# A change to a kernel

A Trainium2 kernel in raw Bass. Each change is traced through the code before it is run; then its result is given, and at the end why.

## The inputs

From the reference program:

~~~python
kernel_name = 'mk_xattn_ffn_d1_seqx_r4_57d4df'
~~~

The reference program's inputs, by name, type and shape:

~~~text
x: float32 [16, 112, 256]
ctx_1024: float32 [16, 375, 256]
mask_BxS2_ik0: int32 [16, 375]
L0_xattn_Wq: float32 [256, 256]
L0_xattn_bq: float32 [256]
L0_xattn_Wk: float32 [256, 256]
L0_xattn_bk: float32 [256]
L0_xattn_Wv: float32 [256, 256]
L0_xattn_bv: float32 [256]
L0_xattn_Wo: float32 [256, 256]
L0_xattn_bo: float32 [256]
L0_ffn_router_w: float32 [256, 8]
L0_ffn_w1: float32 [8, 256, 512]
L0_ffn_w2: float32 [8, 512, 256]
~~~

## The kernel

This version passes the check below. Parts that the changes do not touch are left out, as marked.

~~~python
from contextlib import ExitStack
import concourse.bass as bass
from concourse import mybir
F32 = mybir.dt.float32
F32R = mybir.dt.float32r
I32 = mybir.dt.int32
ALU = mybir.AluOpType
ACT = mybir.ActivationFunctionType
AX = mybir.AxisListType
P = 128
B, S, D = 16, 112, 256
C = 375
# ... lines 13 to 15 left out
KD = D // P
# ... lines 17 to 21 left out
T = B * S
NT = T // P
GB = 4
NG = B // GB
SG = GB * S
TG = 2 * P
# ... lines 28 to 34 stand in the diff
NEG_HI = -1000079360.0
NEG_LO = NEG - NEG_HI
LN_EPS = 1e-5
GATE_EPS = 1e-9
# ... lines 39 to 49 left out
class Batch:
    def __init__(self, i, off):
        self.i, self.off = i, off
        self.par, self.turn, self.n = off % 2, i + off // 2, 2 * i + off
        self.ring, self.lap = off % RINGS, off // RINGS
    def after(self, k):
        return Batch(self.i, self.off + k)
def xattn_moe_kernel(nc, x_rows, x_tiles, ctx_t, mask, wq_t, wk_t, wv_t, wo_t, bq, bk, bv, bo,
                     router_w, w1, w2, out):
    ctx = ExitStack()
    with ctx:
        def sem(name):
            return ctx.enter_context(nc.semaphore(name))
        base = (nc.sbuf_base + 63) // 64 * 64
        cursor = {"at": base, "top": base}
        def sb(name, shape, dt=F32):
            size = 4
            for n in shape[1:]:
                size *= n
            off = cursor["at"]
            cursor["at"] += (size + 63) // 64 * 64
            cursor["top"] = max(cursor["top"], cursor["at"])
            return nc.alloc_sbuf_tensor_at(name, shape, dt, offset=off)
        ident = sb("ident", [P, P])
        th = sb("attn_t_hi", [P, KD, T], F32R)
        tl = sb("attn_t_lo", [P, KD, T], F32R)
        wh = sb("attn_w_hi", [P, 4, KD, D], F32R)
        wl = sb("attn_w_lo", [P, 4, KD, D], F32R)
# ... lines 78 to 80 left out
        bo_b = sb("bo_b", [P, D])
        bq_c = sb("bq_c", [P, KD])
        bk_c = sb("bk_c", [P, KD])
        bv_c = sb("bv_c", [P, KD])
        stats = sb("stats", [P, B, 6])
        moments = sb("moments", [P, B, 2])
        std = sb("std", [P, B])
# ... lines 88 to 97 stand in the diff
        shared = cursor["at"]
        xh = [sb(f"x_t_hi{p}", [P, KD, SG], F32R) for p in range(2)]
        xl = [sb(f"x_t_lo{p}", [P, KD, SG], F32R) for p in range(2)]
        q_end = cursor["at"]
        def expert_buffers(p):
            return (sb(f"w1_hi{p}", [P, KD, F], F32R), sb(f"w1_lo{p}", [P, KD, F], F32R),
                    sb(f"w2_hi{p}", [P, KF, D], F32R), sb(f"w2_lo{p}", [P, KF, D], F32R))
        cursor["at"] = shared
        expert_even = expert_buffers(0)
        cursor["at"] = max(q_end, cursor["at"])
        attn_start = cursor["at"]
# ... lines 109 to 137 left out
        queries_end, cursor["at"] = cursor["at"], xr_at
        ks.append(sb(f"k_stack{RINGS - 1}", [P, HALF, CP], F32R))
        qs.append(sb(f"q_stack{RINGS - 1}", [P, HALF, 2 * S], F32R))
        assert cursor["at"] <= xr_at + 4 * (B * D + KD * SG), "the last ring lies where x and the first q_hi were"
        cursor["at"] = queries_end
        cursor["at"] = attn_start
        x2 = sb("x2", [P, NT, D])
        assert cursor["at"] <= attn_start + 6 * KD * CP * 4, "x2 lies where the context's parts were"
        hidden_at = cursor["at"]
        hf = [sb(f"h_f32{p}", [P, KF, TG]) for p in range(2)]
        hh = [sb(f"h_hi{p}", [P, KF, TG], F32R) for p in range(2)]
        hl = [sb(f"h_lo{p}", [P, KF, TG], F32R) for p in range(2)]
        hidden_end, cursor["at"] = cursor["at"], hidden_at
        is_place = sb("is_place", [P, TOP, NT, P], F32R)
        is_its_block = sb("is_its_block", [P, TOP, NT, NB])
        block_token = sb("block_token", [P, TOP, NT, NB], F32R)
        assert cursor["at"] <= hidden_end, "the lists are made where the hidden rows come"
# ... lines 155 to 160 stand in the diff
        gates = [sb(f"gate{n}", [P, NT, E]) for n in range(7)]
        chosen = sb("chosen_experts", [P, TOP, NT, E])
        of_chosen = sb("of_chosen", [P, TOP, NT, E])
        both = sb("both_experts", [P, NT + 1, E], F32R)
        gcol = [sb(f"gate_col{n}", [P, NT]) for n in range(4)]
        place = sb("place", [P, TOP, NT])
        place_i = sb("place_i", [P, TOP, NT], I32)
        block_i = sb("block_of_i", [P, TOP, NT], I32)
        block_of = sb("block_of", [P, TOP, NT])
        in_block = sb("in_block", [P, TOP, NT])
        weight = sb("weight", [P, TOP, NT])
        weight_hi = sb("weight_hi", [P, TOP, NT], F32R)
        weight_lo = sb("weight_lo", [P, TOP, NT], F32R)
# ... lines 174 to 179 stand in the diff
        st2 = sb("stats2", [P, NT, 6])
        mo2 = sb("moments2", [P, NT, 2])
        rph = sb("router_padded_hi", [P, KD, P], F32R)
        rpl = sb("router_padded_lo", [P, KD, P], F32R)
        logits_t = [sb(f"logits_t{p}", [E, TG]) for p in range(2)]
        zeros = sb("zeros", [P, D])
        ones = sb("ones", [P, P], F32R)
        earlier = sb("earlier", [P, P], F32R)
        block_start = sb("block_start", [P, E, T // TG])
        rows_below = sb("rows_below", [P, E, E])
        step_no = sb("step_no", [1, STEPS, E])
        is_block = sb("is_block", [P, E, T // TG])
# ... lines 192 to 195 left out
        passed = sb("passed", [1, STEPS, E])
        step_expert = sb("step_expert", [1, STEPS])
        expert_of = sb("expert_of_step", [1, STEPS], I32)
        w_raw = w_raw0, (sb("w1_raw1", [P, KD, F]), sb("w2_raw1", [P, KF, D]))
        w1h, w1l, w2h, w2l = zip(expert_even, expert_buffers(1))
        assert cursor["top"] <= nc.sbuf_usable_end, (cursor, nc.sbuf_usable_end)
        ps = ctx.enter_context(nc.psum_tensor("ps", [P, 8, 512], F32))
        mask_scratch = nc.dram_tensor("mask_scratch", [B, 4, CP], F32).ap()
# ... lines 204 to 210 stand in the diff
        q_stacked = [sem(f"q_stacked{p}") for p in range(RINGS)]
        mx_stacked = [sem(f"mx_stacked{p}") for p in range(RINGS)]
        q_written = [sem(f"q_written{p}") for p in range(2)]
        bias_in, vo_bias_in, xr_first_in, xr_rest_in, x2_in, rw_in = (sem(n) for n in (
            "bias_in", "vo_bias_in", "xr_first_in", "xr_rest_in", "x2_in", "rw_in"))
        zeros_set, const_set, ident_set, filled = (sem(n) for n in (
            "zeros_set", "const_set", "ident_set", "filled"))
        wh_ready, wl_ready, rw_ready = (sem(n) for n in (
            "wh_ready", "wl_ready", "rw_ready"))
        ch_ready, cl_ready = (sem(n) for n in ("ch_ready", "cl_ready"))
        keep_in = [sem(f"keep_in{p}") for p in range(2)]
        mask_in, mask_pad, masked_set, mask_rows_ready, mask_written = (sem(n) for n in (
            "mask_in", "mask_pad", "masked_set", "mask_rows_ready", "mask_written"))
        kproj_done, kf_ready, kh_ready, kl_ready = (sem(n) for n in (
            "kproj_done", "kf_ready", "kh_ready", "kl_ready"))
        vproj_done, vx_ready = (sem(n) for n in (
            "vproj_done", "vx_ready"))
        smax_done, max_read, maxt_done, mx_ready = (sem(n) for n in (
            "smax_done", "max_read", "maxt_done", "mx_ready"))
        st_done, pf_ready, pv_done = (sem(n) for n in (
            "st_done", "pf_ready", "pv_done"))
        ot_ready, ott_done, rsum_ready, an_ready, at_done = (sem(n) for n in (
            "ot_ready", "ott_done", "rsum_ready", "an_ready", "at_done"))
        th_ready, tl_ready = (sem(n) for n in (
            "th_ready", "tl_ready"))
        stats_ready, mom_ready, std_ready, rstd_ready, xn_ready = (sem(n) for n in (
            "stats_ready", "mom_ready", "std_ready", "rstd_ready", "xn_ready"))
        xt_done, xh_ready, xl_ready = (sem(n) for n in (
            "xt_done", "xh_ready", "xl_ready"))
        qproj_done, qf_ready, qh_ready, ql_ready = (sem(n) for n in (
            "qproj_done", "qf_ready", "qh_ready", "ql_ready"))
        xb_ready, oproj_done, resid_added, chain_step, xn2_ready = (sem(n) for n in (
            "xb_ready", "oproj_done", "resid_added", "chain_step", "xn2_ready"))
        ft_done, fh_ready, fl_ready, route_done = (sem(n) for n in (
            "ft_done", "fh_ready", "fl_ready", "route_done"))
        pads_set, padded, lt_ready, logits_done = (sem(n) for n in (
            "pads_set", "padded", "lt_ready", "logits_done"))
        logits_read, shifted_ready, gate_exp = (sem(n) for n in (
            "logits_read", "shifted_ready", "gate_exp"))
        h_done, hf_ready, hh_ready, hl_ready, w1h_ready, w1l_ready, w2h_ready, w2l_ready = (sem(n) for n in (
# ... lines 251 to 265 stand in the diff
        block = ctx.enter_context(nc.Block())
        def early(b, n):
            return isinstance(b.n, int) and b.n < n
        def has(b):
            return not isinstance(b.n, int) or 0 <= b.n < B
        def is_step(t):
            return not isinstance(t.n, int) or 0 <= t.n < STEPS
        @block.sync
        def _(sp):
            def load_ctx(b):
                if not early(b, 2):
                    sp.wait_ge(ch_ready, b.n - 1)
                    sp.wait_ge(cl_ready, b.n - 1)
                for k in range(KD):
                    sp.dma_start(c_raw[b.par][:, k, 0:C], ctx_t[k, :, bass.ds(b.n, 1), :]
                                 .rearrange("p a n -> p (a n)")).then_inc(ctx_in[b.par], 16)
            def load_keep(b):
                if not early(b, 2):
                    sp.wait_ge(kf_ready, KD * (b.n - 1))
                sp.dma_start(keep[b.par][:, :], keep_scratch[bass.ds(b.n, 1), :].to_broadcast([P, CP]))\
                    .then_inc(keep_in[b.par], 16)
            def stack_queries(b):
# ... lines 288 to 291 left out
                for a in range(2):
                    row = PARTS * DK * a
                    sp.dma_start(qs[b.ring][row:row + PARTS * DK, :, S * a:S * (a + 1)].bitcast(F32),
                                 q_scratch[a, :, :, S * b.n:S * (b.n + 1)]
                                 .rearrange("c (d q) n -> (c d) q n", q=HALF)).then_inc(q_stacked[b.ring], 16)
                sp.dma_start(ks[b.ring][R_MASK:ROWS, :, :].bitcast(F32),
                             mask_scratch[b.n:b.n + 1, :, :].rearrange("a p n -> p a n")
                             .to_broadcast([4, HALF, CP])).then_inc(q_stacked[b.ring], 16)
            def stack_keys(b):
                for c, src in enumerate((kh, kh, kl)):
                    if c != 1:
                        sp.wait_ge((kh_ready, kl_ready)[c // 2], b.n + 1)
                    for a in range(2):
                        row = DK * (PARTS * a + c)
                        sp.dma_start(ks[b.ring][row:row + DK, :, :].bitcast(F32), src[:, a, :].bitcast(F32))\
                            .then_inc(k_stacked[b.ring], 16)
            def stack_max(b):
                for r in range(2):
                    sp.wait_ge(mx_ready, 2 * b.n + r + 1)
                    sp.dma_start(qs[b.ring][R_MAX + r:R_MAX + r + 1, :, :].bitcast(F32)
                                 .rearrange("p q (a n) -> p (q a) n", a=2), mx[:, r, :].bitcast(F32))\
                        .then_inc(mx_stacked[b.ring], 16)
            def turn(b):
# ... lines 315 to 323 left out
            def load_rows(group, done):
                sp.dma_start(xr[:, group, :], x_rows[group].rearrange("b s d -> s b d")).then_inc(done, 16)
# ... lines 326 to 354 left out
            sp.dma_start(bo_b[:, :], bo.to_broadcast([P, D])).then_inc(vo_bias_in, 16)
# ... lines 356 to 373 left out
                sp.wait_ge(q_written[p], 96 * NG // 2)
            for b in range(B):
                turn(Batch(0, b))
# ... lines 377 to 393 stand in the diff
                if not early(t, 2):
                    sp.wait_ge(low_ready, t.n - 1)
                sp.dma_start(w_raw[t.par][part][:, :, :], w[bass.ds(e, 1), :, :, :].rearrange("a k p n -> p (a k) n"))\
                    .then_inc(arrived[t.par], 16)
# ... lines 398 to 401 left out
            def step(t):
                if is_step(t.after(2)):
                    load_w1(t.after(2))
                if is_step(t.after(1)):
                    load_w2(t.after(1))
            zeroth = Batch(0, 0)
            load_w1(zeroth)
            load_w2(zeroth)
# ... lines 410 to 418 stand in the diff
            for p in range(2):
                last = pool.memset(c_raw[p][:, :, C:CP], 0.0)
            last.then_inc(zeros_set, 1)
# ... lines 422 to 424 left out
            pool.affine_select(out=ident[:, :], in_=ident[:, :], compare_op=ALU.not_equal, fill=1.0, base=0,
                               pattern=[[-1, P]], channel_multiplier=1).then_inc(ident_set, 1)
            pool.wait_ge(ident_set, 2)
            def ctx_low(b):
                pool.wait_ge(ch_ready, b.n + 1)
                pool.tensor_tensor(cl[b.par][:, :, :], c_raw[b.par][:, :, :], ch[b.par][:, :, :].bitcast(F32),
                                   ALU.subtract).then_inc(cl_ready, 1)
            def key_low(b):
                pool.wait_ge(kh_ready, b.n + 1)
                if not early(b, 1):
                    before = b.after(-1)
                    pool.wait_ge(k_stacked[before.ring], 96 * (before.lap + 1))
                pool.tensor_tensor(kl[:, :, :], kf[:, :, :], kh[:, :, :].bitcast(F32), ALU.subtract)\
                    .then_inc(kl_ready, 1)
            def mask_rows():
                pool.wait_ge(mask_in, 16)
                pool.wait_ge(mask_pad, 1)
                pool.tensor_scalar(masked[:, :], m_all[:, :], 0.0, None, ALU.is_equal).then_inc(masked_set, 1)
# ... lines 443 to 478 left out
            query_low(3)
            for p in range(2):
                pool.wait_ge(q_written[p], 96 * NG // 2)
# ... lines 482 to 490 stand in the diff
            def turn(b):
                if has(b.after(2)):
                    key_low(b.after(2))
                if has(b.after(3)):
                    ctx_low(b.after(3))
            for b in range(B + 1):
                turn(Batch(0, b))
# ... lines 498 to 502 left out
            pool.memset(zeros[:, :], 0.0).then_inc(tri_set, 1)
            pool.wait_ge(tri_set, 1)
            pool.affine_select(out=earlier[:, :], in_=ones[:, :].bitcast(F32), compare_op=ALU.is_gt, fill=0.0, base=0,
                               pattern=[[1, P]], channel_multiplier=-1).then_inc(tri_set, 1)
            pool.wait_ge(x2_in, 16)
            pool.wait_ge(vo_bias_in, 16)
            for g in range(NTG):
                pair = slice(2 * g, 2 * g + 2)
# ... lines 511 to 542 stand in the diff
                act.wait_ge(aw_in[n], 16)
                act.copy(wh[:, n, :, :], wraw[n]).then_inc(wh_ready, 1)
            def ctx_high(b):
                act.wait_ge(ctx_in[b.par], 32 * (b.turn + 1))
                if early(b, 2):
# ... lines 548 to 550 left out
                act.copy(ch[b.par][:, :, :], c_raw[b.par][:, :, :]).then_inc(ch_ready, 1)
            def key_high(b):
                act.wait_ge(kf_ready, 2 * (b.n + 1))
                if not early(b, 1):
                    before = b.after(-1)
                    act.wait_ge(k_stacked[before.ring], 96 * (before.lap + 1))
                act.copy(kh[:, :, :], kf[:, :, :]).then_inc(kh_ready, 1)
            def values(b, last):
                v = vx[b.par][:, :, :, 0:DK]
# ... lines 560 to 630 left out
            def turn(b):
# ... lines 632 to 666 left out
            def w1_high(t):
                act.wait_ge(w1_in[t.par], 16 * (t.turn + 1))
                if not early(t, 2):
                    act.wait_ge(h_done, t.n - 1)
                act.copy(w1h[t.par][:, :, :], w_raw[t.par][0][:, :, :]).then_inc(w1h_ready, 1)
            def silu(t):
                act.wait_ge(h_done, t.n + 1)
                if not early(t, 2):
                    act.wait_ge(hl_ready, t.n - 1)
                    act.wait_ge(y_done, t.n - 1)
                src = ps[:, 2 * t.par:2 * t.par + 2, :].rearrange("p a (b n) -> p (a b) n", b=2)
                act.activation(hf[t.par][:, :, :], src, ACT.Silu).then_inc(hf_ready, 1)
                act.activation(hh[t.par][:, :, :], src, ACT.Silu).then_inc(hh_ready, 1)
            def w2_high(t):
                act.wait_ge(w2_in[t.par], 16 * (t.turn + 1))
                if not early(t, 2):
                    act.wait_ge(y_done, t.n - 1)
                act.copy(w2h[t.par][:, :, :], w_raw[t.par][1][:, :, :]).then_inc(w2h_ready, 1)
            def step(t):
                if is_step(t.after(1)):
                    w1_high(t.after(1))
                    rows_high(t.after(1))
                if is_step(t):
                    silu(t)
                    w2_high(t)
            def copy_logits_t(g):
# ... lines 693 to 695 left out
                act.copy(logits_t[g % 2][:, :], ps[0:E, BK_LT, 0:TG]).then_inc(lt_ready, 1)
            for g in range(NTG):
                flat_high(g)
                if g >= 1:
                    copy_logits_t(g - 1)
            copy_logits_t(NTG - 1)
            act.wait_ge(shifted_ready, 1)
# ... lines 703 to 708 stand in the diff
                dve.wait_ge(wh_ready, n + 1)
                dve.tensor_tensor(wl[:, n, :, :], wraw[n], wh[:, n, :, :].bitcast(F32), ALU.subtract)\
                    .then_inc(wl_ready, 1)
            def keys(b, t):
                if t == 0:
                    dve.wait_ge(keep_in[b.par], 16 * (b.turn + 1))
                    if not early(b, 1):
                        dve.wait_ge(kl_ready, b.n)
                dve.wait_ge(kproj_done, 2 * b.n + t + 1)
                dve.scalar_tensor_tensor(out=kf[:, t, :], in0=ps[:, BK_KV + t, 0:CP], scalar=bk_c[:, t:t + 1],
                                         in1=keep[b.par][:, :], op0=ALU.add, op1=ALU.mult).then_inc(kf_ready, 1)
            def attn_low(b):
                dve.wait_ge(th_ready, KD * (b.n + 1))
                for k in range(KD):
                    col = slice(S * b.n, S * (b.n + 1))
                    dve.scalar_tensor_tensor(out=tl[:, k, col], in0=ps[:, BK_AT, S * k:S * (k + 1)],
                                             scalar=bv_c[:, k:k + 1], in1=th[:, k, col].bitcast(F32),
                                             op0=ALU.add, op1=ALU.subtract).then_inc(tl_ready, 1)
# ... lines 727 to 733 left out
            def max_rows(b):
                dve.wait_ge(maxt_done, b.n + 1)
                if not early(b, 1):
                    before = b.after(-1)
                    dve.wait_ge(mx_stacked[before.ring], 32 * (before.lap + 1))
# ... lines 739 to 742 left out
            def normalise(b):
# ... lines 744 to 750 left out
                dve.tensor_tensor(ah[:, :].rearrange("p (a q d) -> p q a d", a=2, q=HALF), o[:, :, :, 0:DK],
                                  rsum[:, :].rearrange("p (q a b) -> p q a b", a=2, b=1)
                                  .to_broadcast([S, HALF, 2, DK]), ALU.mult).then_inc(an_ready, 1)
# ... lines 754 to 765 left out
            def normalise_x(g):
# ... lines 767 to 770 left out
                for b in range(GB * g, GB * (g + 1)):
                    dve.tensor_scalar(xr[:, b, :], xr[:, b, :], moments[0:S, b, 0:1], rstd[0:S, b:b + 1],
                                      ALU.subtract, ALU.mult).then_inc(xn_ready, 1)
# ... lines 774 to 777 left out
            def queries(g):
                for t in range(KD):
# ... lines 780 to 782 left out
                    dve.tensor_scalar(qf[:, t, :], ps[:, (2, BK_OUT)[t], 0:SG], bq_c[:, t:t + 1], DK ** -0.5,
                                      ALU.add, ALU.mult).then_inc(qf_ready, 1)
# ... lines 785 to 818 left out
            def turn(b):
# ... lines 820 to 835 left out
            def step(ins):
                n_steps[0] += 1
                ins.then_inc(chain_step, 1)
                dve.wait_ge(chain_step, n_steps[0])
            def residual(g):
                dve.wait_ge(oproj_done, g + 1)
                dve.wait_ge(xb_ready, g + 1)
                dve.tensor_tensor(x2[:, 2 * g:2 * g + 2, :], ps[:, g, :].rearrange("p (n d) -> p n d", n=2),
                                  x2[:, 2 * g:2 * g + 2, :], ALU.add).then_inc(resid_added, 1)
                if g >= 1:
                    row_stats(g - 1)
            def row_stats(g):
                dve.wait_ge(resid_added, g + 1)
# ... lines 849 to 887 left out
            def find_first():
                dve.wait_ge(logits_done, NTG)
# ... lines 890 to 907 left out
            def place_rows():
# ... lines 909 to 913 left out
                step(dve.tensor_tensor(blocks_to[:, :, :], blocks[:, :].rearrange("p (a e) -> p a e", a=1)
                                       .to_broadcast([P, E, E]), rows_below[:, :, :], ALU.mult))
                step(dve.tensor_reduce(first_row[:, :], blocks_to[:, :, :], AX.X, ALU.add))
                step(dve.tensor_tensor(t0[:, :, :], ps[:, BK_RANK, 0:NT * E].rearrange("p (n e) -> p n e", n=NT),
                                       first_row[:, :].rearrange("p (a e) -> p a e", a=1).to_broadcast([P, NT, E]),
                                       ALU.add))
                step(dve.tensor_tensor(of_chosen[:, :, :, :], each_choice(t0), chosen[:, :, :, :], ALU.mult))
                step(dve.tensor_reduce(place[:, :, :], of_chosen[:, :, :, :], AX.X, ALU.add))
# ... lines 922 to 924 left out
                step(dve.scalar_tensor_tensor(out=in_block[:, :, :], in0=block_of[:, :, :], scalar=-float(P),
                                              in1=place[:, :, :], op0=ALU.mult, op1=ALU.add))
            def by_block(src):
                return src[:, :, :].rearrange("p c (n a) -> p c n a", a=1).to_broadcast([P, TOP, NT, NB])
            def token_blocks():
                dve.wait_ge(numbers_set, 2)
                step(dve.tensor_tensor(is_its_block[:, :, :, :], by_block(block_of),
# ... lines 932 to 938 stand in the diff
                dve.tensor_tensor(is_place[:, c, tiles, :],
# ... lines 940 to 955 stand in the diff
                step(dve.tensor_copy(row_weight_lo[:, :], ps[:, BK_WEIGHT, NB:2 * NB]))
                step(dve.tensor_tensor(row_weight[:, :], ps[:, BK_WEIGHT, 0:NB], row_weight_lo[:, :], ALU.add))
            def plan_steps():
                step(dve.scalar_tensor_tensor(out=block_end[:, :], in0=first_row[:, :], scalar=1.0 / TG, in1=blocks[:, :],
                                              op0=ALU.mult, op1=ALU.add))
                step(dve.tensor_tensor(passed[:, :, :], block_end[0:1, :].rearrange("p (a e) -> p a e", a=1)
                                       .to_broadcast([1, STEPS, E]), step_no[:, :, :], ALU.is_le))
                step(dve.tensor_reduce(step_expert[:, :], passed[:, :, :], AX.X, ALU.add))
                step(dve.tensor_scalar(step_expert[:, :], step_expert[:, :], float(E - 1), None, ALU.min))
                dve.tensor_copy(expert_of[:, :], step_expert[:, :]).then_inc(table_ready, 1)
            def weigh():
                dve.wait_ge(gate_exp, 1)
                step(dve.tensor_reduce(c0[:, :], expd[:, :, :], AX.X, ALU.add))
                step(dve.reciprocal(c1[:, :], c0[:, :]))
                step(dve.tensor_tensor(t0[:, :, :], expd[:, :, :], wide2(c1), ALU.mult))
                step(dve.tensor_tensor(t1[:, :, :], t0[:, :, :], both[:, 0:NT, :].bitcast(F32), ALU.mult))
                step(dve.tensor_reduce(c2[:, :], t1[:, :, :], AX.X, ALU.add))
# ... lines 973 to 975 left out
                step(dve.tensor_tensor(of_chosen[:, :, :, :], each_choice(cw), chosen[:, :, :, :], ALU.mult))
                step(dve.tensor_reduce(weight[:, :, :], of_chosen[:, :, :, :], AX.X, ALU.add))
                step(dve.tensor_copy(weight_hi[:, :, :], weight[:, :, :]))
                step(dve.tensor_tensor(weight_lo[:, :, :], weight[:, :, :], weight_hi[:, :, :].bitcast(F32), ALU.subtract))
            def rows_low(t):
                dve.wait_ge(rh_ready, t.n + 1)
                dve.tensor_tensor(fl[t.par][:, :, :], ps[:, BK_T + t.par, :].rearrange("p (k n) -> p k n", k=KD),
                                  fh[t.par][:, :, :].bitcast(F32), ALU.subtract).then_inc(rl_ready, 1)
            def split_low(t, raw, high, low, ready, done):
                dve.wait_ge(ready, t.n + 1)
                dve.tensor_tensor(low[t.par][:, :, :], raw[:, :, :], high[t.par][:, :, :].bitcast(F32),
                                  ALU.subtract).then_inc(done, 1)
            def h_low(t):
                dve.wait_ge(hh_ready, t.n + 1)
                dve.tensor_tensor(hl[t.par][:, :, :], hf[t.par][:, :, :], hh[t.par][:, :, :].bitcast(F32),
                                  ALU.subtract).then_inc(hl_ready, 1)
            def weigh_y(t):
                if early(t, 1):
# ... lines 994 to 1000 stand in the diff
            def expert_step(t):
                after = t.after(1)
                if is_step(after):
                    split_low(after, w_raw[after.par][0], w1h, w1l, w1h_ready, w1l_ready)
# ... lines 1005 to 1007 left out
                if is_step(t):
                    h_low(t)
                    split_low(t, w_raw[t.par][1], w2h, w2l, w2h_ready, w2l_ready)
            for b in range(T // TG):
                dve.memset(block_start[:, :, b:b + 1], float(TG * b))
            for e in range(E):
                if e:
                    dve.memset(rows_below[:, e, 0:e], float(TG))
                dve.memset(rows_below[:, e, e:E], 0.0)
            for n in range(STEPS):
# ... lines 1018 to 1029 left out
            for g in range(NTG):
                flat_low(g)
                if g + 2 < NTG:
# ... lines 1033 to 1041 left out
            places_in_block(1, 0)
            places_in_block(1, 1)
            weight_blocks(0)
            list_tokens()
# ... lines 1046 to 1051 stand in the diff
                for n, (lhs, rhs) in enumerate(terms):
                    last = pe.matmul(o, lhs, rhs, start=n == 0, stop=n == len(terms) - 1)
                return last
            def project_keys(b, t):
                if t == 0:
                    pe.wait_ge(ch_ready, b.n + 1)
                    pe.wait_ge(cl_ready, b.n + 1)
                    if early(b, 4):
# ... lines 1060 to 1063 left out
                elif not early(b, 4):
                    pe.wait_ge(an_ready, b.n - 3)
                m = slice(t * P, (t + 1) * P)
                product(ps[:, BK_KV + t, 0:CP],
                        [(w[:, 0, k, m], c[b.par][:, k, :]) for k in range(KD)
# ... lines 1069 to 1083 left out
            def head_scores(b, turns):
                for s in turns:
                    if s == 0:
                        pe.wait_ge(q_stacked[b.ring], 48 * (b.lap + 1))
                        pe.wait_ge(k_stacked[b.ring], 96 * (b.lap + 1))
# ... lines 1089 to 1095 left out
                    pe.matmul(ps[0:S, BK_MAX + a, 0:CP], qs[b.ring][0:R_MAX, q, S * a:S * (a + 1)],
                              ks[b.ring][0:R_MAX, q, :], start=True, stop=True).then_inc(smax_done, 1)
# ... lines 1098 to 1100 left out
            def quad_scores(b, j):
                if j == 0:
                    pe.wait_ge(mx_stacked[b.ring], 32 * (b.lap + 1))
# ... lines 1104 to 1139 left out
            def turn(b):
# ... lines 1141 to 1147 left out
                def outputs(of, j):
# ... lines 1149 to 1262 left out
            def rank():
# ... lines 1264 to 1268 left out
                for n in range(NT):
                    last = pe.matmul(ps[:, BK_RANK, (n + 1) * E:wide].rearrange("p (n e) -> p n e", e=E), ones[:, :],
                                     both[:, n:n + 1, :].to_broadcast([P, NT - n, E]), start=False, stop=n == NT - 1)
                last.then_inc(ranked, 1)
            def list_rows():
                pe.wait_ge(token_blocks_ready, 1)
                tiles = [(c, n) for c in range(TOP) for n in range(NT)]
                for c, n in tiles:
                    if n % HALF_NT == 0:
                        pe.wait_ge(places_ready, TOP * c + n // HALF_NT + 1)
# ... lines 1279 to 1286 stand in the diff
                last.then_inc(weights_listed, 1)
            def rows_transpose(t):
                pe.wait_ge(rows_in[t.ring], 32 * (t.lap + 1))
                if not early(t, 2):
                    pe.wait_ge(rl_ready, t.n - 1)
                for k in range(KD):
                    for a in range(2):
                        last = pe.transpose(ps[:, BK_T + t.par, TG * k + P * a:TG * k + P * (a + 1)],
                                            rows[t.ring][:, a, k * P:(k + 1) * P], ident[:, :])
                last.then_inc(rt_done, 1)
            def hidden(t):
                pe.wait_ge(rl_ready, t.n + 1)
                pe.wait_ge(w1l_ready, t.n + 1)
                if not early(t, 2):
                    pe.wait_ge(hh_ready, t.n - 1)
                for f in range(KF):
                    c = slice(f * P, (f + 1) * P)
                    last = product(ps[:, 2 * t.par + f // 2, TG * (f % 2):TG * (f % 2 + 1)],
# ... lines 1305 to 1307 left out
            def expert_out(t):
                pe.wait_ge(hl_ready, t.n + 1)
                pe.wait_ge(w2l_ready, t.n + 1)
                if not early(t, 2):
                    pe.wait_ge(y_copied, 2 * (t.n - 1))
# ... lines 1313 to 1317 left out
                last.then_inc(y_done, 1)
            def step(t):
                if is_step(t):
                    hidden(t)
                if is_step(t.after(1)):
                    rows_transpose(t.after(1))
                if is_step(t.after(-1)):
                    expert_out(t.after(-1))
# ... lines 1326 to 1381 left out
~~~

## The check

Each version is built for the chip and then run in the instruction-level simulator with its race detector on. The run must end, and the outputs must be finite and agree with the reference within bounds. A version can fail by a data race, a semaphore race, a deadlock, NaN or inf, wrong values, a read of memory that it has not written, or a refusal by the build. The simulator fills memory that was never written with NaN and refuses most reads of bytes that still belong to an earlier tile.

## Change 1, to the kernel above

~~~diff
--- before.py
+++ after.py
@@ -28,7 +28,7 @@
 NTG = T // TG
 TOP = 2
 STEPS = T * TOP // TG + E - 1
-TP = T + TG
+TP = TOP * T + TG
 NB = 2 * STEPS
 HALF_NT = NT // 2
 NEG = -1.0e9
@@ -88,10 +88,11 @@
         rstd = sb("rstd", [P, B])
         pos = sb("gate_pos", [P, NT, E])
         eps_c = sb("eps_c", [P, 1])
-        numbers_i = sb("numbers_i", [P, P + 2 * NB + NT], I32)
-        numbers = sb("numbers", [P, P + 2 * NB + NT])
+        numbers_i = sb("numbers_i", [P, P + 3 * NB + TOP * NT], I32)
+        numbers = sb("numbers", [P, P + 3 * NB + TOP * NT])
         place_no, block_no = numbers[:, 0:P], numbers[:, P:P + NB]
-        token_no, spare_no = numbers[:, P + NB:P + NB + NT], numbers[:, P + NB + NT:P + 2 * NB + NT]
+        spare_no, spare_y_no = numbers[:, P + NB:P + 2 * NB], numbers[:, P + 2 * NB:P + 3 * NB]
+        token_no = numbers[:, P + 3 * NB:P + 3 * NB + TOP * NT]
         w_raw0 = sb("w1_raw0", [P, KD, F]), sb("w2_raw0", [P, KF, D])
         wraw = [w_raw0[0][:, 0:2, 0:256], w_raw0[0][:, 0:2, 256:512],
                 w_raw0[1][:, 0:2, :], w_raw0[1][:, 2:4, :]]
@@ -155,6 +156,10 @@
         cursor["at"] = hidden_end
         fh = [sb(f"flat_t_hi{p}", [P, KD, TG], F32R) for p in range(2)]
         fl = [sb(f"flat_t_lo{p}", [P, KD, TG], F32R) for p in range(2)]
+        flat_end, cursor["at"] = cursor["at"], hidden_at
+        chosen_y = sb("chosen_y", [P, NTG, TOP, 2, D])
+        assert cursor["at"] <= flat_end, "the tokens' outputs come where the hidden rows were"
+        cursor["at"] = flat_end
         rows = [sb(f"rows{p}", [P, 2, D]) for p in range(RINGS)]
         yo = [sb(f"y_out{p}", [P, 2, D]) for p in range(2)]
         xn2 = sb("xn2", [P, NT, D])
@@ -174,6 +179,8 @@
         block_weight = sb("block_weight", [P, TOP, NT, 2, NB], F32R)
         spare = sb("spare", [P, NB])
         token_i = sb("token_of_row", [P, NB], I32)
+        spare_y = sb("spare_y", [P, NB])
+        y_row_i = sb("y_row_of_row", [P, NB], I32)
         row_weight = sb("weight_of_row", [P, NB])
         row_weight_lo = sb("weight_lo_of_row", [P, NB])
         nw = [sb(f"newton{n}", [P, NT]) for n in range(4)]
@@ -204,7 +211,7 @@
         keep_scratch = nc.dram_tensor("keep_scratch", [B, CP], F32).ap()
         q_scratch = nc.dram_tensor("q_scratch", [KD, PARTS, P, T], F32).ap()
         xn_rows = nc.dram_tensor("xn_rows", [TP, D], F32).ap()
-        total = nc.dram_tensor("total", [TP, D], F32).ap()
+        y_rows = nc.dram_tensor("y_rows", [TOP * T + STEPS * TG, D], F32).ap()
         aw_in = [sem(f"aw_in{n}") for n in range(4)]
         ctx_in = [sem(f"ctx_in{p}") for p in range(2)]
         k_stacked = [sem(f"k_stacked{p}") for p in range(RINGS)]
@@ -251,15 +258,17 @@
             "h_done", "hf_ready", "hh_ready", "hl_ready", "w1h_ready", "w1l_ready", "w2h_ready", "w2l_ready"))
         consts_set, tri_set, both_ready, ranked, table_ready = (sem(n) for n in (
             "consts_set", "tri_set", "both_ready", "ranked", "table_ready"))
-        numbers_set, xn_written, total_written = (sem(n) for n in (
-            "numbers_set", "xn_written", "total_written"))
+        numbers_set, xn_written = (sem(n) for n in (
+            "numbers_set", "xn_written"))
         token_blocks_ready, weight_blocks_ready, places_ready = (sem(n) for n in (
             "token_blocks_ready", "weight_blocks_ready", "places_ready"))
         tokens_listed, weights_listed, list_ready = (sem(n) for n in (
             "tokens_listed", "weights_listed", "list_ready"))
         rt_done, rh_ready, rl_ready = (sem(n) for n in ("rt_done", "rh_ready", "rl_ready"))
-        y_done, y_copied, y_added, out_written = (sem(n) for n in (
-            "y_done", "y_copied", "y_added", "out_written"))
+        y_done, y_copied, pair_added, out_written = (sem(n) for n in (
+            "y_done", "y_copied", "pair_added", "out_written"))
+        y_stored = [sem(f"y_stored{p}") for p in range(2)]
+        chosen_in = [sem(f"chosen_in{g}") for g in range(NTG)]
         rows_in = [sem(f"rows_in{p}") for p in range(RINGS)]
         w1_in = [sem(f"w1_in{p}") for p in range(2)]
         w2_in = [sem(f"w2_in{p}") for p in range(2)]
@@ -377,17 +386,14 @@
             sp.wait_ge(vproj_done, 2 * B)
             sp.dma_start(x2[:, :, :], x_tiles.rearrange("n p d -> p n d")).then_inc(x2_in, 16)
             sp.wait_ge(tri_set, 1)
-            for rows_of, done in ((xn_rows, xn_written), (total, total_written)):
-                sp.dma_start(rows_of[T:TP, :].rearrange("(p n) d -> p n d", n=2),
-                             zeros[:, :].rearrange("p (a d) -> p a d", a=1).to_broadcast([P, 2, D])).then_inc(done, 16)
-            def token_rows(rows_of, g):
-                return rows_of[g * TG:(g + 1) * TG, :].rearrange("(n p) d -> p n d", p=P)
-            for g in range(NTG):
-                sp.wait_ge(resid_added, g + 1)
-                sp.dma_start(token_rows(total, g), x2[:, 2 * g:2 * g + 2, :]).then_inc(total_written, 16)
+            sp.dma_start(xn_rows[TOP * T:TP, :].rearrange("(p n) d -> p n d", n=2),
+                         zeros[:, :].rearrange("p (a d) -> p a d", a=1).to_broadcast([P, 2, D])).then_inc(xn_written, 16)
+            def pair_rows(rows_of, c, g):
+                return rows_of[c * T + g * TG:c * T + (g + 1) * TG, :].rearrange("(n p) d -> p n d", p=P)
             for g in range(NTG):
                 sp.wait_ge(xn2_ready, g + 1)
-                sp.dma_start(token_rows(xn_rows, g), xn2[:, 2 * g:2 * g + 2, :]).then_inc(xn_written, 16)
+                for c in range(TOP):
+                    sp.dma_start(pair_rows(xn_rows, c, g), xn2[:, 2 * g:2 * g + 2, :]).then_inc(xn_written, 16)
             sp.wait_ge(table_ready, 1)
             def load_w(t, part, w, low_ready, arrived):
                 e = sp.value_load(expert_of[0:1, t.n:t.n + 1], min_val=0, max_val=E - 1)
@@ -410,9 +416,12 @@
             load_w1(zeroth.after(1))
             for n in range(STEPS - 1):
                 step(Batch(0, n))
-            sp.wait_ge(y_added, 16 * 2 * STEPS)
-            sp.dma_start(out, total[0:T, :].rearrange("(n p) d -> n p d", p=P)).then_inc(out_written, 16)
-            sp.wait_ge(out_written, 16)
+            for p in range(2):
+                sp.wait_ge(y_stored[p], 32 * ((STEPS + 1 - p) // 2))
+            for g in range(NTG):
+                for c in range(TOP):
+                    sp.dma_start(chosen_y[:, g, c, :, :], pair_rows(y_rows, c, g)).then_inc(chosen_in[g], 16)
+            sp.wait_ge(out_written, 16 * NTG)
         @block.gpsimd
         def _(pool):
             pool.memset(m_all[:, C:CP], 0).then_inc(mask_pad, 1)
@@ -482,9 +491,9 @@
             fill(range(6, N_FILLS))
             pool.iota(numbers_i[:, 0:P], pattern=[[1, P]], base=0, channel_multiplier=0)
             pool.iota(numbers_i[:, P:P + NB], pattern=[[1, NB]], base=0, channel_multiplier=0)
-            pool.iota(numbers_i[:, P + NB:P + NB + NT], pattern=[[P, NT]], base=1, channel_multiplier=1)
-            pool.iota(numbers_i[:, P + NB + NT:P + 2 * NB + NT], pattern=[[0, STEPS], [P, 2]], base=T + 1,
-                      channel_multiplier=1)\
+            pool.iota(numbers_i[:, P + NB:P + 2 * NB], pattern=[[0, STEPS], [P, 2]], base=TOP * T + 1, channel_multiplier=1)
+            pool.iota(numbers_i[:, P + 2 * NB:P + 3 * NB], pattern=[[P, NB]], base=TOP * T + 1, channel_multiplier=1)
+            pool.iota(numbers_i[:, P + 3 * NB:P + 3 * NB + TOP * NT], pattern=[[P, TOP * NT]], base=1, channel_multiplier=1)\
                 .then_inc(numbers_set, 1)
             pool.wait_ge(numbers_set, 1)
             pool.tensor_copy(numbers[:, :], numbers_i[:, :]).then_inc(numbers_set, 1)
@@ -511,32 +520,29 @@
                 pool.tensor_tensor(x2[:, pair, :], x2[:, pair, :],
                                    bo_b[:, :].rearrange("p (a n) -> p a n", a=1).to_broadcast([P, 2, D]),
                                    ALU.add).then_inc(xb_ready, 1)
-            def token_of(t, a):
-                return bass.IndirectOffsetOnAxis(ap=token_i[:, 2 * t.n + a:2 * t.n + a + 1], axis=0)
+            def row_of(list_i, t, a):
+                return bass.IndirectOffsetOnAxis(ap=list_i[:, 2 * t.n + a:2 * t.n + a + 1], axis=0)
             def gather_rows(t):
                 if early(t, 1):
-                    pool.wait_ge(xn_written, 16 * (NTG + 1))
+                    pool.wait_ge(xn_written, 16 * (TOP * NTG + 1))
                     pool.wait_ge(list_ready, 1)
                 if not early(t, RINGS):
                     pool.wait_ge(rt_done, t.n - RINGS + 1)
                 for a in range(2):
-                    pool.indirect_dma_start(rows[t.ring][:, a, :], None, xn_rows, token_of(t, a))\
+                    pool.indirect_dma_start(rows[t.ring][:, a, :], None, xn_rows, row_of(token_i, t, a))\
                         .then_inc(rows_in[t.ring], 16)
-            def add_rows(t):
+            def store_rows(t):
                 pool.wait_ge(y_copied, 2 * (t.n + 1))
                 if early(t, 1):
-                    pool.wait_ge(total_written, 16 * (NTG + 1))
-                else:
-                    pool.wait_ge(y_added, 16 * 2 * t.n)
+                    pool.wait_ge(list_ready, 2)
                 for a in range(2):
-                    pool.indirect_dma_start(total, token_of(t, a), yo[t.par][:, a, :], None, compute_op=ALU.add)\
-                        .then_inc(y_added, 16)
+                    pool.indirect_dma_start(y_rows, row_of(y_row_i, t, a), yo[t.par][:, a, :], None).then_inc(y_stored[t.par], 16)
             for n in range(-RINGS, STEPS + 1):
                 t = Batch(0, n)
                 if is_step(t.after(RINGS)):
                     gather_rows(t.after(RINGS))
                 if is_step(t.after(-1)):
-                    add_rows(t.after(-1))
+                    store_rows(t.after(-1))
         @block.scalar
         def _(act):
             def attn_weight(n):
@@ -703,6 +709,10 @@
             act.activation(gates[2][:, :, :], gates[1][:, :, :], ACT.Exp).then_inc(gate_exp, 1)
             for n in range(-1, STEPS):
                 step(Batch(0, n))
+            for g in range(NTG):
+                act.wait_ge(pair_added, TOP * (g + 1))
+                act.dma_start(out[2 * g:2 * g + 2].rearrange("n p d -> p n d"), x2[:, 2 * g:2 * g + 2, :])\
+                    .then_inc(out_written, 16)
         @block.vector
         def _(dve):
             def attn_weight_low(n):
@@ -932,7 +942,7 @@
                                        block_no.rearrange("p (c n a) -> p c n a", c=1, n=1)
                                        .to_broadcast([P, TOP, NT, NB]), ALU.is_equal))
                 dve.tensor_tensor(block_token[:, :, :, :], is_its_block[:, :, :, :],
-                                  token_no.rearrange("p (c n a) -> p c n a", c=1, a=1)
+                                  token_no.rearrange("p (c n a) -> p c n a", c=TOP, a=1)
                                   .to_broadcast([P, TOP, NT, NB]), ALU.mult).then_inc(token_blocks_ready, 1)
             def places_in_block(c, half):
                 tiles = slice(HALF_NT * half, HALF_NT * (half + 1))
@@ -940,16 +950,21 @@
                                   in_block[:, c, tiles].rearrange("p (n a) -> p n a", a=1).to_broadcast([P, HALF_NT, P]),
                                   place_no.rearrange("p (n a) -> p n a", n=1).to_broadcast([P, HALF_NT, P]),
                                   ALU.is_equal).then_inc(places_ready, 1)
-            def weight_blocks(part):
-                dve.tensor_tensor(block_weight[:, :, :, part, :], is_its_block[:, :, :, :],
-                                  by_block((weight_hi, weight_lo)[part]).bitcast(F32), ALU.mult)\
-                    .then_inc(weight_blocks_ready, 1)
+            def weight_blocks(c):
+                for part, w in enumerate((weight_hi, weight_lo)):
+                    dve.tensor_tensor(block_weight[:, c, :, part, :], is_its_block[:, c, :, :],
+                                      w[:, c, :].rearrange("p (n a) -> p n a", a=1).to_broadcast([P, NT, NB]).bitcast(F32),
+                                      ALU.mult).then_inc(weight_blocks_ready, 1)
             def list_tokens():
                 dve.wait_ge(tokens_listed, 1)
                 listed = ps[:, BK_TOKEN, 0:NB]
                 step(dve.scalar_tensor_tensor(out=spare[:, :], in0=listed, scalar=0.0, in1=spare_no,
                                               op0=ALU.is_equal, op1=ALU.mult))
                 dve.scalar_tensor_tensor(out=token_i[:, :], in0=listed, scalar=-1.0, in1=spare[:, :],
+                                         op0=ALU.add, op1=ALU.add).then_inc(list_ready, 1)
+                step(dve.scalar_tensor_tensor(out=spare_y[:, :], in0=listed, scalar=0.0, in1=spare_y_no,
+                                              op0=ALU.is_equal, op1=ALU.mult))
+                dve.scalar_tensor_tensor(out=y_row_i[:, :], in0=listed, scalar=-1.0, in1=spare_y[:, :],
                                          op0=ALU.add, op1=ALU.add).then_inc(list_ready, 1)
             def list_weights():
                 dve.wait_ge(weights_listed, 1)
@@ -994,7 +1009,7 @@
                     list_weights()
                 dve.wait_ge(y_done, t.n + 1)
                 if not early(t, 2):
-                    dve.wait_ge(y_added, 16 * 2 * (t.n - 1))
+                    dve.wait_ge(y_stored[t.par], 32 * t.turn)
                 for a in range(2):
                     dve.tensor_scalar(yo[t.par][:, a, :], ps[:, BK_Y + t.par, D * a:D * (a + 1)],
                                       row_weight[:, 2 * t.n + a:2 * t.n + a + 1], None, ALU.mult).then_inc(y_copied, 1)
@@ -1046,6 +1061,13 @@
             weight_blocks(1)
             for n in range(-1, STEPS + 1):
                 expert_step(Batch(0, n))
+            for g in range(NTG):
+                dve.wait_ge(chosen_in[g], 16 * TOP)
+                pair = x2[:, 2 * g:2 * g + 2, :]
+                for c in range(TOP):
+                    if c:
+                        dve.wait_ge(pair_added, TOP * g + c)
+                    dve.tensor_tensor(pair, pair, chosen_y[:, g, c, :, :], ALU.add).then_inc(pair_added, 1)
         @block.tensor
         def _(pe):
             def product(o, terms):
@@ -1279,8 +1301,9 @@
                     last = pe.matmul(ps[:, BK_TOKEN, 0:NB], is_place[:, c, n, :], block_token[:, c, n, :],
                                      start=(c, n) == tiles[0], stop=(c, n) == tiles[-1])
                 last.then_inc(tokens_listed, 1)
-                pe.wait_ge(weight_blocks_ready, 2)
                 for c, n in tiles:
+                    if n == 0:
+                        pe.wait_ge(weight_blocks_ready, 2 * (c + 1))
                     last = pe.matmul(ps[:, BK_WEIGHT, 0:2 * NB], is_place[:, c, n, :],
                                      block_weight[:, c, n, :, :].rearrange("p a b -> p (a b)"),
                                      start=(c, n) == tiles[0], stop=(c, n) == tiles[-1])
~~~

### Trace

1. Diff in order.
   - Constants: `TP` becomes `TOP * T + TG`. The number tiles grow, with slices `spare_no`, `spare_y_no` and `token_no`.
   - SBUF: `chosen_y` is laid at `hidden_at`; `spare_y` and `y_row_i` are added.
   - DRAM: `total` gives way to `y_rows`.
   - Semaphores: `total_written` and `y_added` go; `pair_added`, `y_stored[2]` and `chosen_in[NTG]` come.
   - SP: `xn_rows` is written once per choice, and outputs are loaded back at the end.
   - Pool: five iotas, a gather by `token_i`, a plain scatter by `y_row_i`.
   - ACT: output DMAs at the end.
   - DVE: `token_no` per choice, `weight_blocks(c)`, a second list, a new wait in `weigh_y`, final additions.
   - PE: the wait on `weight_blocks_ready` moves inside the tile loop.

2. Sizes: T = 1792, NT = 14, TG = 256, NTG = 7, TOP = 2. The line defining E is left out; with E experts, STEPS = 13 + E and NB = 2·STEPS. TP = 3584 + 256 = 3840.

3. Numbers. `token_no` entry i = 14c + n on partition p is 128i + 1 + p. For c = 1, n = 0 it is 1793 + p, and the last is 13·128 + 1792 + 128 = 3584. The rearrange with `c=TOP, a=1` gives [P, 2, 14, 1], matching the broadcast. `spare_no` has base 3585 and steps 0 and 128, so it yields rows 3584 to 3839 after the -1, inside TP. `spare_y_no` entry j yields 3584 + 128j + p, last 3584 + 256·STEPS - 1, the last row of `y_rows`. The five slices tile the row without gap. All iotas run on Pool, with each core on its own partitions, and the copy waits for the last iota's increment; each core works its share in order.

4. Does F32R still hold the token number? `block_token` is F32R and its maximum rises from 1792 to 3584. `NEG_HI` = -3815·2^18 is the high part that the code splits off, an odd 12-bit integer, so 12 significant bits survive. 3584 is below 4096, hence every value is exact. One match per row adds only zeros in PSUM. The spare numbers stay in F32 on DVE, exact below 2^24.

5. `xn_rows` writes: one zero DMA plus 7·2 token DMAs, 15·16 = 240. Pool waits `16 * (TOP * NTG + 1)` = 240, the full sum. Rows 0..1791 and 1792..3583 both carry the same `xn2`, and 3584..3839 the zeros, so each gathered index names written bytes.

6. Lists. `token_i` raises `list_ready` to 1, `y_row_i` to 2; both come from DVE in order, so the gather's wait for 1 is met by the first alone. `spare_y` is written under `step`, which waits before it is read. `store_rows(0)` waits for 2.

7. The new PSUM reads of `BK_TOKEN` come after `list_ready` reaches 1. Could PE overwrite that bank through `rows_transpose(0)`, which waits only for `rows_in`? PE first passes `weight_blocks_ready` at 4 inside `list_rows`, and the fourth increment comes from `weight_blocks(1)`, issued after `list_tokens()` on DVE, a strict FIFO. Those reads end first.

8. The moved PE wait. `weight_blocks(0)` now raises the count to 2 before `list_tokens()`, so PE may write `BK_WEIGHT` for c = 0 while DVE reads `BK_TOKEN`. Formerly the wait for 2 needed the second call, after `list_tokens()`. One bank under both names would collide; the PSUM page of the Trainium skill makes a TensorE write beside a VectorE read of one bank and quadrant an error. The values are left out. `list_weights` reads `BK_WEIGHT` in `weigh_y(0)`, when hidden banks 0 to 3, both `BK_T` banks and `BK_Y` may already be in use, which points to the other `BK_Y` bank. `BK_TOKEN` carries its own name; nothing printed equates the two. Shapes agree: `block_weight[:, c, :, part, :]` and `is_its_block[:, c, :, :]` are both [P, NT, NB]. Both weight parts are finished in `weigh` with `step`. The PE reads of c = 1 wait for 4.

9. Stores. For t = 0 two DMAs bring `y_stored[0]` to 32. `weigh_y(2)` has turn 1 and waits for 32 before rewriting `yo[0]`; t = 3 waits for 32 on the odd one; t = 4 waits for 64. A third pair on a semaphore cannot start before `y_copied` of its step, which follows the wait, so no partial sums mix. At the end SP waits 32·((STEPS+1)//2) and 32·(STEPS//2), all steps of each parity.

10. Are the unordered scatters disjoint? Each (token, choice) has one place, so its row number appears once, and empty places have a row each through `spare_y_no`. Stores of steps t and t+1 may overlap in time but hit different rows. This also meets the DMA page's rule in the Trainium skill that scatter indices be unique within a DMA. All 3584 pair rows are written before being read back.

11. `chosen_y` takes 7·2·2·256·4 = 28672 bytes. The hidden tiles, with KF = 4 as the 512-column slices of `w_raw0` indicate, take 6·4096 = 24576 and the flat ones 4·2048 = 8192; the end is 32768, so the assertion holds. It covers `hf`, `hh`, `hl` and both `fh`. Does SP overwrite live data? `y_stored` full implies `y_copied`, which implies `y_done` at STEPS, after every PE read; DVE reads of `hf`, `hh` and `fh` precede on its queue, and ACT's writes were awaited through `hh_ready` and `rh_ready`.

12. End. `chosen_in[g]` gets 2·16 = 32 = `16 * TOP`. DVE adds c = 0, raises `pair_added` to 2g+1, waits for it, and adds c = 1. For g = 0: 1, then 2; for g = 3: 7, then 8; for g = 6: 13, then 14. ACT waits 2, 8 and 14 there, then issues its DMA; SP waits 16·7 = 112. `x2` lies before `hidden_at` and after the even expert buffers, so its residual, bias included, survives. Both sides of each output DMA are [P, 2, D]. A DMA issued from ACT is allowed.

13. Removed: the copy of `x2` to `total` and its waits on `resid_added`. DVE awaits each `resid_added` in `row_stats`, so the later additions read finished rows. Space growth is about 1 KiB; the total cannot be formed.

14. No fault is established. The riskiest new access is the early `BK_WEIGHT` matmul beside DVE's read of `BK_TOKEN`, closed only by the banks being distinct; the overlay of `chosen_y` is closed by `sp.wait_ge(y_stored[p], 32 * ((STEPS + 1 - p) // 2))`. A pass is expected.

Verdict before the run: it passes the check (chance of passing: 86 in 100).

### Result

The version passed the check. It also gave the right result on a Trainium2 chip.

## Why change 1 passed

A near version failed with a data race:

~~~text
RaceCondition: Single-core race (core 0)
WRITE(y_rows) without proper synchronization with prior op WRITE(y_rows) that updates y_stored0 to 272, but this WRITE only waited on y_stored0 >= 256. Both are SDMA packets (numbered per (queue, engine) ring, over the whole run, in the order their producers registered them): prior is packet #74 on SWDGE queue 0 (qPoolDynamic) engine 8; current is packet #76 on SWDGE queue 0 (qPoolDynamic) engine 8: same ring (engine 8), but no packet from #74 up to (not including) #76 carries DMB or WB, and a bit on the later packet itself orders nothing before it. Remedy: DMB or WB on the earlier packet (or  [cut]
[cut]
~~~

From that version to this one:

~~~diff
--- before.py
+++ after.py
@@ -89,8 +89,9 @@
         pos = sb("gate_pos", [P, NT, E])
         eps_c = sb("eps_c", [P, 1])
-        numbers_i = sb("numbers_i", [P, P + 2 * NB + TOP * NT], I32)
-        numbers = sb("numbers", [P, P + 2 * NB + TOP * NT])
+        numbers_i = sb("numbers_i", [P, P + 3 * NB + TOP * NT], I32)
+        numbers = sb("numbers", [P, P + 3 * NB + TOP * NT])
         place_no, block_no = numbers[:, 0:P], numbers[:, P:P + NB]
-        spare_no, token_no = numbers[:, P + NB:P + 2 * NB], numbers[:, P + 2 * NB:P + 2 * NB + TOP * NT]
+        spare_no, spare_y_no = numbers[:, P + NB:P + 2 * NB], numbers[:, P + 2 * NB:P + 3 * NB]
+        token_no = numbers[:, P + 3 * NB:P + 3 * NB + TOP * NT]
         w_raw0 = sb("w1_raw0", [P, KD, F]), sb("w2_raw0", [P, KF, D])
         wraw = [w_raw0[0][:, 0:2, 0:256], w_raw0[0][:, 0:2, 256:512],
@@ -179,4 +180,6 @@
         spare = sb("spare", [P, NB])
         token_i = sb("token_of_row", [P, NB], I32)
+        spare_y = sb("spare_y", [P, NB])
+        y_row_i = sb("y_row_of_row", [P, NB], I32)
         row_weight = sb("weight_of_row", [P, NB])
         row_weight_lo = sb("weight_lo_of_row", [P, NB])
@@ -209,5 +212,5 @@
         q_scratch = nc.dram_tensor("q_scratch", [KD, PARTS, P, T], F32).ap()
         xn_rows = nc.dram_tensor("xn_rows", [TP, D], F32).ap()
-        y_rows = nc.dram_tensor("y_rows", [TP, D], F32).ap()
+        y_rows = nc.dram_tensor("y_rows", [TOP * T + STEPS * TG, D], F32).ap()
         aw_in = [sem(f"aw_in{n}") for n in range(4)]
         ctx_in = [sem(f"ctx_in{p}") for p in range(2)]
@@ -490,5 +493,6 @@
             pool.iota(numbers_i[:, P:P + NB], pattern=[[1, NB]], base=0, channel_multiplier=0)
             pool.iota(numbers_i[:, P + NB:P + 2 * NB], pattern=[[0, STEPS], [P, 2]], base=TOP * T + 1, channel_multiplier=1)
-            pool.iota(numbers_i[:, P + 2 * NB:P + 2 * NB + TOP * NT], pattern=[[P, TOP * NT]], base=1, channel_multiplier=1)\
+            pool.iota(numbers_i[:, P + 2 * NB:P + 3 * NB], pattern=[[P, NB]], base=TOP * T + 1, channel_multiplier=1)
+            pool.iota(numbers_i[:, P + 3 * NB:P + 3 * NB + TOP * NT], pattern=[[P, TOP * NT]], base=1, channel_multiplier=1)\
                 .then_inc(numbers_set, 1)
             pool.wait_ge(numbers_set, 1)
@@ -517,6 +521,6 @@
                                    bo_b[:, :].rearrange("p (a n) -> p a n", a=1).to_broadcast([P, 2, D]),
                                    ALU.add).then_inc(xb_ready, 1)
-            def token_of(t, a):
-                return bass.IndirectOffsetOnAxis(ap=token_i[:, 2 * t.n + a:2 * t.n + a + 1], axis=0)
+            def row_of(list_i, t, a):
+                return bass.IndirectOffsetOnAxis(ap=list_i[:, 2 * t.n + a:2 * t.n + a + 1], axis=0)
             def gather_rows(t):
                 if early(t, 1):
@@ -526,10 +530,12 @@
                     pool.wait_ge(rt_done, t.n - RINGS + 1)
                 for a in range(2):
-                    pool.indirect_dma_start(rows[t.ring][:, a, :], None, xn_rows, token_of(t, a))\
+                    pool.indirect_dma_start(rows[t.ring][:, a, :], None, xn_rows, row_of(token_i, t, a))\
                         .then_inc(rows_in[t.ring], 16)
             def store_rows(t):
                 pool.wait_ge(y_copied, 2 * (t.n + 1))
+                if early(t, 1):
+                    pool.wait_ge(list_ready, 2)
                 for a in range(2):
-                    pool.indirect_dma_start(y_rows, token_of(t, a), yo[t.par][:, a, :], None).then_inc(y_stored[t.par], 16)
+                    pool.indirect_dma_start(y_rows, row_of(y_row_i, t, a), yo[t.par][:, a, :], None).then_inc(y_stored[t.par], 16)
             for n in range(-RINGS, STEPS + 1):
                 t = Batch(0, n)
@@ -956,4 +962,8 @@
                                               op0=ALU.is_equal, op1=ALU.mult))
                 dve.scalar_tensor_tensor(out=token_i[:, :], in0=listed, scalar=-1.0, in1=spare[:, :],
+                                         op0=ALU.add, op1=ALU.add).then_inc(list_ready, 1)
+                step(dve.scalar_tensor_tensor(out=spare_y[:, :], in0=listed, scalar=0.0, in1=spare_y_no,
+                                              op0=ALU.is_equal, op1=ALU.mult))
+                dve.scalar_tensor_tensor(out=y_row_i[:, :], in0=listed, scalar=-1.0, in1=spare_y[:, :],
                                          op0=ALU.add, op1=ALU.add).then_inc(list_ready, 1)
             def list_weights():
~~~

The most breakable place is the scatter in `store_rows`: nothing on Pool makes step t + 1 wait for step t's stores, so their rows must differ. Filled places name one (token, choice) row each. Empty places rely on `spare_y_no`, whose iota `pattern=[[P, NB]]`, `base=TOP * T + 1` gives column j, after the -1, row 3584 + 128j + p; `y_rows` grew to `TOP * T + STEPS * TG` to hold them.

The near version scattered by `token_i`, whose spare numbers `[[0, STEPS], [P, 2]]` repeat every step. Its `y_stored0` reaches 272 = 8·32 + 16 at the first store of step 16, and the 256 waited for is DVE's `y_stored[t.par]` wait of that step, carried by `y_copied`. The later write is likely step 17's first store, whose empty places name the same rows; the message does not name the pair. Packets #74 and #76 fit two stores per step.

The message says that sharing a ring did not order the two writes, and offers a barrier bit on the earlier packet as a remedy; the DMA page of the Trainium skill gives the rule for a kernel author: dependent DMAs are ordered by a wait for the full completion count, not by sharing a queue or engine. `pair_rows` reads only rows below 3584, so the clashing rows never reach the output; no chip run of the near version is shown.

The trace in hindsight. Step 10 decided it: it asked whether the unordered scatters are disjoint and closed that with one row per (token, choice) and `spare_y_no` for empty places, after step 3 had worked out its range. The recount agrees: 15·16 = 240 on `xn_written`, 32 per step on `y_stored`, 28672 bytes within 32768, 16·7 = 112 on `out_written`. Step 8 rested on left-out bank constants, step 11 on an inferred KF, and step 13 on an unseen last `row_stats` call and an unformed space total. The pass settles, for the checker, the bank doubt and the space doubt. Step 14 ranked the bank question as riskiest, while the near version broke at the scatter.

To carry over. When an accumulating scatter chained by a semaphore becomes plain scatters that may be in flight together, check that every index, the padding entries included, names a different row across all DMAs that no wait separates.
